# A change to a kernel

A Trainium2 kernel in Tile for eight cores. Each change is traced through the code before it is run; then its result is given, and at the end why.

## The inputs

From the reference program:

~~~python
kernel_name = 'mk_conv_preact_d1_conv_nchw64_6bfd1a'
_drawn_inputs = setup_float32
def setup_float32(seed: int = 0):
    np.random.seed(seed)
    _w = jnp.asarray
    def _rec_inputs():
        import jax
        import jax.numpy as jnp
        _gk = jax.random.key(0)
        x = -0.000125 + 0.9999 * jax.random.normal(jax.random.fold_in(_gk, 1), (32, 64, 128, 128), jnp.float32)
        return x
    x = _rec_inputs()
    def _L0_conv_setup():
        import jax, jax.numpy as jnp
        import numpy as np
        B, CIN, COUT = (32, 64, 64)
        H = W = 128
        N_HEADS = 4
        MODES_X, MODES_Y = (64, 512)
        MPX = MODES_X // N_HEADS
        MPY = MODES_Y // N_HEADS
        WY = MPY // 2 + 1
        key = jax.random.key(0)
        k1, k2, k3 = jax.random.split(key, 3)
        x = jax.random.normal(k1, (B, CIN, H, W), dtype=jnp.float32)
        weights_real = jax.random.normal(k2, (N_HEADS, CIN, COUT, MPX, WY), dtype=jnp.float32) * 0.01
        weights_imag = jax.random.normal(k3, (N_HEADS, CIN, COUT, MPX, WY), dtype=jnp.float32) * 0.01
        bias = jnp.zeros((COUT, 1, 1), dtype=jnp.float32)
        return {'x': x, 'weights_real': weights_real, 'weights_imag': weights_imag, 'bias': bias}
    _L0_conv_all = _L0_conv_setup()
    _L0_conv_in = {k: v for k, v in _L0_conv_all.items() if k in ('weights_real', 'weights_imag', 'bias', )}
    del _L0_conv_all
    return {
        "x": x,
        "L0_conv_weights_real": _L0_conv_in["weights_real"],
        "L0_conv_weights_imag": _L0_conv_in["weights_imag"],
        "L0_conv_bias": _L0_conv_in["bias"],
    }
def setup_float32(seed=0):
    import zlib
    import numpy as np
    out = dict(_drawn_inputs(seed))
    spreads = {'L0_conv_bias': (0.0, 0.1)}
    factors = {}
    for name, (base, spread) in spreads.items():
        noise = np.random.default_rng([zlib.crc32(name.encode()), seed]).standard_normal(out[name].shape)
        drawn = base * np.exp(spread * noise) if base else spread * noise
        out[name] = jnp.asarray(drawn.astype(out[name].dtype))
    for name, factor in factors.items():
        out[name] = (out[name] * factor).astype(out[name].dtype)
    return out
def setup_inputs():
    return {k: jnp.asarray(v).astype(jnp.bfloat16) for k, v in setup_float32(0).items()}
~~~

## The kernel

This version passes the check below.

~~~python
import numpy as np
import ml_dtypes
from concourse import mybir
from concourse.libnrt import PhysicalAddress, get_dma_mask_from_physical, logical_to_physical_core_id
DT = mybir.dt.bfloat16
F32 = mybir.dt.float32
ALU = mybir.AluOpType
ACTF = mybir.ActivationFunctionType
GROUPS = [list(range(8))]
NB = 4
OD, OC, OS, ON, OP, OT, OG, OH, NCST = 0, 256, 321, 386, 452, 580, 836, 964, 1092
def input_shard_spec():
    return {
        "x": (("core_a", "core_b", "hbm"), None, None, None),
        "L0_conv_weights_real": (("core_a", "core_b"), None, None, "hbm", None),
        "L0_conv_weights_imag": (("core_a", "core_b"), None, None, "hbm", None),
    }
def _constants():
    s = 1.0 / np.sqrt(128.0)
    n = np.arange(128)
    c = np.zeros((128, NCST), np.float64)
    kx = np.arange(64)
    for q in range(2):
        h = 2 * (n % 64) + q
        phi = 2 * np.pi * ((h[:, None] * kx[None, :]) % 128) / 128
        blk = np.stack([np.cos(phi), -np.sin(phi)], axis=-1)
        c[:, OD + 128 * q : OD + 128 * (q + 1)] = s * blk.reshape(128, 128)
    ky = np.arange(65)
    th = 2 * np.pi * ((n[:, None] * ky[None, :]) % 128) / 128
    C, S = np.cos(th), np.sin(th)
    C[:, 64], S[:, 64] = 0.0, (-1.0) ** n
    c[:, OC : OC + 65] = s * C
    c[:, OS : OS + 65] = s * S
    c[:, ON : ON + 65] = -s * C
    for i in range(64):
        c[64 + i, OP + i] = -1.0
        c[i, OP + 64 + i] = 1.0
    for r in range(128):
        c[r, OT + r] = 1.0
        if r % 2 == 1:
            c[r, OT + 128 + r - 1] = -1.0
        else:
            c[r, OT + 128 + r + 1] = 1.0
    k = np.arange(64)
    a = np.where(k == 0, 1.0, 2.0)
    c[0:64, OG : OG + 128] = s * a[:, None] * np.cos(2 * np.pi * ((k[:, None] * n[None, :]) % 128) / 128)
    k = np.arange(1, 64)
    c[64:127, OG : OG + 128] = s * 2.0 * np.sin(2 * np.pi * ((k[:, None] * n[None, :]) % 128) / 128)
    c[127, OG : OG + 128] = s * (-1.0) ** n
    for kk in range(128):
        kxh, R, g, cc = kk // 64, (kk // 8) % 8, (kk // 2) % 4, kk % 2
        kxx = 8 * R + 4 * kxh + g
        for q in range(2):
            h = 2 * np.arange(64) + q
            phi = 2 * np.pi * ((h * kxx) % 128) / 128
            c[kk, OH + 64 * q : OH + 64 * (q + 1)] = s * (np.cos(phi) if cc == 0 else -np.sin(phi))
    f = np.zeros((128, 193), np.float32)
    f[:, 0:128] = 1.0
    sel = ((n % 64) // 2)[:, None] == np.arange(32)[None, :]
    f[:, 128:160] = sel
    f[:, 160:192] = sel
    f[:, 192] = np.where(n < 64, 128.0, 0.0)
    return c.astype(ml_dtypes.bfloat16), f
def kernel(tc, ins, outs):
    nc = tc.nc
    Pool = mybir.EngineType.Pool
    x, wr, wi, bias = ins["x"], ins["L0_conv_weights_real"], ins["L0_conv_weights_imag"], ins["L0_conv_bias"]
    out = outs[0]
    cst_np, f_np = _constants()
    cst_d = nc.inline_tensor(cst_np, name="cst_d")
    f_d = nc.inline_tensor(f_np, name="f_d")
    pid = nc.sync.partition_id()
    def mm(o, l, r, start=True, stop=True):
        nc.tensor.matmul(o, l, r, start=start, stop=stop, skip_group_check=True)
    with (
        tc.sbuf_pool(name="one", bufs=1) as one,
        tc.sbuf_pool(name="two", bufs=2) as two,
        tc.sbuf_pool(name="xp", bufs=8) as xp,
        tc.psum_pool(name="ps", bufs=4) as pp,
    ):
        cst = one.tile([128, NCST], DT, name="cst")
        fst = one.tile([128, 193], F32, name="fst")
        bia = one.tile([1, 64], DT, name="bia")
        bia128 = one.tile([1, 64], DT, name="bia128")
        W = one.tile([128, 64, 8, 65], DT, name="W")
        Yr = one.tile([128, 2, 2, 65, 32], DT, name="Yr")
        lnd = one.tile([128, 3, 7168], DT, name="lnd")
        land = [lnd[:, i, :].rearrange("p (r c f) -> p r c f", r=7, c=4) for i in range(3)]
        early = lnd[:].rearrange("p a b -> p (a b)")[:, 7168:]
        nc.scalar.dma_start(out=cst[:], in_=cst_d[:, :])
        nc.scalar.dma_start(out=fst[:], in_=f_d[:, :])
        nc.scalar.dma_start(out=bia[:], in_=bias[:, :, :].rearrange("c a b -> (a b) c"))
        nc.vector.tensor_scalar_mul(bia128[:], bia[:], 128.0)
        xt = {}
        def load_x(b, t):
            xx = xp.tile([128, 8, 2, 128], DT, name="xx")
            nc.sync.dma_start(
                out=xx[:].rearrange("k i q w -> k i (q w)"),
                in_=x[b, 16 * t : 16 * t + 16].flatten().rearrange("(i k f) -> k i f", k=128, f=256),
            )
            xt[b, t] = xx
        def load_w(oh):
            for c, w in enumerate((wr, wi)):
                nc.sync.dma_start(
                    out=W[64 * c : 64 * c + 64, 32 * oh : 32 * oh + 32].rearrange("i o m f -> i (o m f)"),
                    in_=w[0, :, 32 * oh : 32 * oh + 32].rearrange("i o m f -> i (o m f)"),
                )
        def stage1(b, t, j, A, bst):
            xx = xt[b, t]
            for g in (j // 2, j // 2 + 1):
                nc.vector.bn_stats(bst[:, 4 * t + g, :], xx[:, 2 * g : 2 * g + 2].rearrange("k i q w -> k (q w) i"))
            ps = pp.tile([128, 2, 512], F32, name="ps")
            for i in range(4):
                for q in range(2):
                    for p in range(2):
                        mm(
                            ps[:, p, 128 * i : 128 * i + 128],
                            xx[64 * p : 64 * p + 64, j + i, q, :],
                            cst[64 * p : 64 * p + 64, OD + 128 * q : OD + 128 * q + 128],
                            start=q == 0,
                            stop=q == 1,
                        )
            ch = 8 * t + j
            dst = A.rearrange("w m (c p) -> w p c m", p=2)[:, :, ch : ch + 4, :]
            src = ps[:].rearrange("w p (i m) -> w p i m", i=4)
            if j == 0 and b == 0:
                nc.vector.tensor_copy(dst, src)
            else:
                nc.scalar.copy(dst, src)
        def stats(bst):
            T = two.tile([128, 2, 32], F32, name="T")
            v = bst[:].rearrange("p g (e s) -> p g e s", e=2)
            sq = T[:, 1, :].rearrange("p (g e) -> p g e", e=2)
            nc.vector.tensor_copy(T[:, 0, :].rearrange("p (g e) -> p g e", e=2), v[:, :, :, 1])
            nc.vector.tensor_tensor(sq, v[:, :, :, 1], v[:, :, :, 1], ALU.mult)
            nc.vector.scalar_tensor_tensor(sq, sq, 256.0, v[:, :, :, 2], ALU.mult, ALU.add)
            ps = pp.tile([128, 2, 512], F32, name="ps")
            mm(ps[:, 0, 0:64], fst[:, 0:128], T[:].rearrange("p s g -> p (s g)"))
            pr = two.tile([128, 2, 32], F32, name="pr")
            nc.vector.tensor_tensor(
                pr[:], ps[:, 0, 0:64].rearrange("p (s g) -> p s g", s=2),
                fst[:, 128:192].rearrange("p (s g) -> p s g", s=2), ALU.mult,
            )
            st = two.tile([128, 6], F32, name="st6")
            nc.vector.tensor_reduce(st[:, 0:2], pr[:], mybir.AxisListType.X, ALU.add)
            nc.vector.tensor_scalar_mul(st[:, 0:1], st[:, 0:1], 1.0 / 128.0)
            nc.vector.tensor_tensor(st[:, 2:3], st[:, 0:1], st[:, 0:1], ALU.mult)
            nc.vector.scalar_tensor_tensor(st[:, 3:4], st[:, 1:2], 1.0 / 32768.0, st[:, 2:3], ALU.mult, ALU.subtract)
            nc.vector.tensor_scalar(st[:, 3:4], st[:, 3:4], 0.0, 1e-5, ALU.max, ALU.add)
            nc.scalar.activation(st[:, 3:4], st[:, 3:4], ACTF.Sqrt)
            nc.vector.reciprocal(st[:, 4:5], st[:, 3:4])
            nc.vector.tensor_tensor(st[:, 5:6], st[:, 0:1], fst[:, 192:193], ALU.mult)
            return st
        def stage2(A, st, Xs, s):
            if True:
                ps = pp.tile([128, 2, 512], F32, name="ps")
                for k in range(8):
                    o = ps[:, k // 4, 65 * (k % 4) : 65 * (k % 4) + 65]
                    re, im = A[:, 2 * (8 * s + k), :], A[:, 2 * (8 * s + k) + 1, :]
                    mm(o[0:64], re, cst[:, OC : OC + 65], stop=False)
                    mm(o[64:128], re, cst[:, OS : OS + 65], stop=False)
                    mm(o[0:64], im, cst[:, OS : OS + 65], start=False)
                    mm(o[64:128], im, cst[:, ON : ON + 65], start=False)
                src = ps[:, :, 0:260]
                dst = Xs[:, s, :].rearrange("p (a f) -> p a f", a=2)
                if s % 2 == 0:
                    nc.scalar.mul(dst, src, st[:, 4:5])
                else:
                    nc.vector.tensor_scalar_mul(dst, src, st[:, 4:5])
                if s == 0:
                    nc.vector.tensor_scalar(
                        Xs[:, 0, 0:1], ps[:, 0, 0:1], st[:, 5:6], st[:, 4:5], ALU.subtract, ALU.mult
                    )
        def a2a1(Xs, Xm):
            with tc.collective(replica_groups=GROUPS, shared_outs=[Xm[:, 0]], sems=1, stream="a") as cc:
                inc = cc.remote_dma_broadcast_einops(
                    Xm[:, 0], Xs, remote_sem=cc.sems[0], rearrange="R p S f -> S p R f"
                )
                cc.wait_inc(cc.sems[0], inc, acquire=[Xm[:, 0]])
        def perm(Xm, i):
            src = Xm[:, 0].rearrange("p r f -> p (r f)")
            dst = Xm[:, 1].rearrange("p r f -> p (r f)")
            if True:
                ps = pp.tile([128, 2, 512], F32, name="ps")
                for j in range(2):
                    lo = 832 * i + 416 * j
                    mm(ps[:, j, 0:416], cst[:, OP : OP + 128], src[:, lo : lo + 416])
                d = dst[:, 832 * i : 832 * i + 832].rearrange("p (a f) -> p a f", a=2)
                if i % 2 == 0:
                    nc.scalar.copy(d, ps[:, :, 0:416])
                else:
                    nc.vector.tensor_copy(d, ps[:, :, 0:416])
        def mix(Xm, kxh, Ym, o0, on, k0):
            xv = Xm[:].rearrange("p c r (e f) -> p (c r e) f", e=2)
            kstep = 1024 // on
            if True:
                kn = min(kstep, 65 - k0)
                ps = pp.tile([128, 2, 512], F32, name="ps")
                psv = ps[:].rearrange("p a (k o) -> p (a k) o", o=on)
                for k in range(kn):
                    for g in range(4):
                        kx = 4 * kxh + g
                        mm(psv[32 * g : 32 * g + 32, k, :], xv[:, :, 65 * g + k0 + k], W[:, o0 : o0 + on, kx, k0 + k])
                a, b = o0 // 32, (o0 + on) // 32
                dst = Ym[:, a:b, k0 : k0 + kn, :]
                src = psv[:, 0:kn, :].rearrange("p k (a o) -> p a k o", o=32)
                if (k0 // kstep) % 2 == 0:
                    nc.vector.tensor_copy(dst, src)
                else:
                    nc.scalar.copy(dst, src)
        def a2a2(Ym, c, kxh, a, b):
            dst = Yr[64 * kxh : 64 * kxh + 64, c % 2, a:b].rearrange("p a k o -> p (a k o)")
            with tc.collective(replica_groups=GROUPS, shared_outs=[dst], sems=1, stream="a") as cc:
                inc = cc.remote_dma_broadcast_einops(
                    dst, Ym[kxh::2, a:b].rearrange("p a k o -> p (a k o)"), remote_sem=cc.sems[0],
                    rearrange="R (g c S) f -> S (R g c) f", sizes={"g": 4, "c": 2},
                )
                cc.wait_inc(cc.sems[0], inc, acquire=[dst])
        def inv_t(c, j):
            ps = pp.tile([128, 2, 512], F32, name="ps")
            for p in range(2):
                for i in range(4):
                    o = 2 * (4 * j + i) + p
                    for sg in range(2):
                        mm(
                            ps[64 * sg : 64 * sg + 64, p, 128 * i : 128 * i + 128],
                            Yr[:, c % 2, o // 32, sg : sg + 64, o % 32],
                            cst[:, OT + 128 * sg : OT + 128 * sg + 128],
                        )
            Yt = two.tile([128, 2, 4, 128], DT, name="Yt")
            nc.scalar.copy(Yt[:].rearrange("k p i m -> k p (i m)"), ps[:])
            bv = bia128[:].rearrange("a (f p) -> a p f", p=2)[:, :, 4 * j : 4 * j + 4]
            nc.vector.tensor_tensor(Yt[0:1, :, :, 0], Yt[0:1, :, :, 0], bv, ALU.add)
            return Yt
        def inv_w(Yt):
            ps = pp.tile([128, 2, 512], F32, name="ps")
            for p in range(2):
                for i in range(4):
                    mm(ps[:, p, 128 * i : 128 * i + 128], Yt[:, p, i, :], cst[:, OG : OG + 128])
            V = two.tile([128, 2, 512], DT, name="V")
            nc.scalar.copy(V[:], ps[:])
            return V
        def inv_h(c, j, V):
            ps = pp.tile([128, 2, 512], F32, name="ps")
            for q in range(2):
                for p in range(2):
                    mm(ps[64 * p : 64 * p + 64, q, :], cst[:, OH + 64 * q : OH + 64 * q + 64], V[:, p, :])
            ot = two.tile([128, 4, 2, 128], DT, name="ot")
            xx = xt[c, j // 2]
            jj = 4 * (j % 2)
            nc.vector.tensor_tensor(
                ot[:], ps[:].rearrange("h q (i w) -> h i q w", i=4), xx[:, jj : jj + 4], ALU.add
            )
            return ot
        def send(c, j, ot, n):
            ld = land[n % 3]
            with tc.collective(
                replica_groups=GROUPS, shared_outs=[ld], sems=1, stream=f"o{n % 2}", alternate_barrier_sems=True
            ) as cc:
                (sem,) = cc.sems
                for arm in tc.SwitchCoreId([Pool], n=128):
                    r = arm.logical % 8
                    tgt = logical_to_physical_core_id(arm.logical - r, arm.node_id_4)
                    if r == 0:
                        inc = 0
                        for q in range(1, 8):
                            src = logical_to_physical_core_id(arm.logical + q, arm.node_id_4)
                            inc += get_dma_mask_from_physical(src, tgt).bit_count()
                        cc.wait_entry_barrier(synchronizes=[])
                        cc.wait_inc(sem, inc, acquire=[ld])
                    else:
                        pa = PhysicalAddress.from_phys(tgt, node_id=arm.node_id_4)
                        cc.remote_dma(
                            ld[:, r - 1], ot[:].rearrange("h c q w -> h c (q w)"), remote_sem=sem,
                            pid=pa.pnc, routing_id=pa.rid,
                            dma_engine_mask=get_dma_mask_from_physical(arm.pa.phys, tgt),
                        )
            with tc.If(pid == 0):
                for r in range(8):
                    nc.sync.dma_start(
                        out=out[NB * r + c, 8 * j : 8 * j + 8].flatten().rearrange("(i k f) -> k i f", k=128, f=256),
                        in_=ot[:].rearrange("k i q w -> k i (q w)") if r == 0 else ld[:, r - 1],
                    )
        tiles = [(b, t) for b in range(NB) for t in range(4)]
        for bt in tiles[:4]:
            load_x(*bt)
        load_w(0)
        for bt in tiles[4:8]:
            load_x(*bt)
        nx = 8
        S = {}
        def s1(c, t, j):
            if t == 0 and j == 0:
                if c == 1:
                    S["A", c] = early[:, 0:8192].rearrange("p (m f) -> p m f", f=64)
                else:
                    S["A", c] = one.tile([128, 128, 64], DT, name="P", tag="P")[:]
                S["bst", c] = two.tile([128, 16, 6], F32, name="bst")
            stage1(c, t, j, S["A", c], S["bst", c])
        def s2(c, s):
            if s == 0:
                S["st", c] = stats(S["bst", c])
                if c == 1:
                    S["Xs", c] = early[:, 8192:12352].rearrange("p (s f) -> p s f", s=8)
                else:
                    S["Xs", c] = two.tile([128, 8, 520], DT, name="Q", tag="Q")[:]
            stage2(S["A", c], S["st", c], S["Xs", c], s)
        def ex1(c):
            S["Xm", c] = one.tile([128, 2, 8, 520], DT, name="Xm", tag="P")
            a2a1(S["Xs", c], S["Xm", c])
        def mx(c, kxh, k0):
            if k0 == 0:
                S["Ym", c, kxh] = two.tile([128, 2, 65, 32], DT, name="Ym", tag="Q")
            mix(S["Xm", c], kxh, S["Ym", c, kxh], 0, 64, k0)
            if k0 == 64:
                a2a2(S["Ym", c, kxh], c, kxh, 0, 2)
        def mx0(oh, kxh, k0):
            mix(S["Xm", 0], kxh, Ym0[kxh], 32 * oh, 32, k0)
            if k0 == 64:
                a2a2(Ym0[kxh], 0, kxh, oh, oh + 1)
        def steps(f, *args):
            return [lambda a=a: f(*a) for a in args]
        def front1(c):
            return steps(s1, *[(c, t, j) for t in range(4) for j in (0, 4)])
        def front2(c):
            return steps(s2, *[(c, s) for s in range(8)])
        def front3(c):
            p = [lambda i=i: perm(S["Xm", c], i) for i in range(5)]
            return p, steps(mx, *[(c, h, k) for h in range(2) for k in range(0, 65, 16)])
        def run(fs):
            for f in fs:
                f()
        run(front1(0))
        run(front2(0))
        ex1(0)
        nc.vector.tensor_copy(W[0:1, 32, 0, 0:1], S["Xm", 0][0:1, 0, 7, 519:520])
        nc.vector.tensor_copy(W[64:65, 32, 0, 0:1], S["Xm", 0][64:65, 0, 7, 519:520])
        load_w(1)
        for i in range(5):
            perm(S["Xm", 0], i)
        Ym0 = [two.tile([128, 2, 65, 32], DT, name="Ym", tag="Q") for _ in range(2)]
        run(steps(mx0, *[(0, h, k) for h in range(2) for k in (0, 32, 64)]))
        run(front1(1))
        run(front2(1))
        plan = {}
        for c in range(NB):
            for j in range(8):
                plan[c, j] = []
        plan[0, 0] = steps(mx0, *[(1, 0, k) for k in (0, 32, 64)])
        plan[0, 1] = steps(mx0, *[(1, 1, k) for k in (0, 32, 64)]) + [lambda: ex1(1)]
        for c in range(1, NB):
            if c > 1:
                f = front1(c)
                plan[c - 2, 6] += f[0:2]
                plan[c - 2, 7] += f[2:5]
                g = front2(c)
                plan[c - 1, 0] += f[5:8] + g[0:1]
                plan[c - 1, 1] += g[1:5]
                plan[c - 1, 2] += g[5:8] + [lambda c=c: ex1(c)]
            p, m = front3(c)
            plan[c - 1, 4] += p + m[0:2]
            plan[c - 1, 5] += m[2:9]
            plan[c - 1, 6] = m[9:10] + plan[c - 1, 6]
        V = inv_w(inv_t(0, 0))
        n = 0
        for c in range(NB):
            for j in range(8):
                todo = plan[c, j]
                k = len(todo)
                ot = inv_h(c, j, V)
                send(c, j, ot, n)
                n += 1
                if j % 2 == 1 and nx < 16:
                    load_x(*tiles[nx])
                    nx += 1
                run(todo[: k // 4])
                if n < 8 * NB:
                    Yt = inv_t(n // 8, n % 8)
                run(todo[k // 4 : k // 2])
                if n < 8 * NB:
                    V = inv_w(Yt)
                run(todo[k // 2 :])
~~~

## The check

Each version is built for the chip and then run in the instruction-level simulator with its race detector on. The run must end, and the outputs must be finite and agree with the reference within bounds. A version can fail by a data race, a semaphore race, a deadlock, NaN or inf, wrong values, a read of memory that it has not written, or a refusal by the build. The simulator fills memory that was never written with NaN and refuses most reads of bytes that still belong to an earlier tile. Tile gives a tile its slot at its first write; tiles of one tag take their slots in the order in which the code first writes them, while other ready work may be reordered; a deadlock over slots is found when the kernel is built.

## Change 1, to the kernel above

~~~diff
--- before.py
+++ after.py
@@ -75,7 +75,7 @@
     with (
         tc.sbuf_pool(name="one", bufs=1) as one,
         tc.sbuf_pool(name="two", bufs=2) as two,
-        tc.sbuf_pool(name="xp", bufs=8) as xp,
+        tc.sbuf_pool(name="xp", bufs=9) as xp,
         tc.psum_pool(name="ps", bufs=4) as pp,
     ):
         cst = one.tile([128, NCST], DT, name="cst")
@@ -83,14 +83,11 @@
         bia = one.tile([1, 64], DT, name="bia")
         bia128 = one.tile([1, 64], DT, name="bia128")
         W = one.tile([128, 64, 8, 65], DT, name="W")
-        Yr = one.tile([128, 2, 2, 65, 32], DT, name="Yr")
+        Yr = one.tile([128, 3, 65, 32], DT, name="Yr")
         lnd = one.tile([128, 3, 7168], DT, name="lnd")
         land = [lnd[:, i, :].rearrange("p (r c f) -> p r c f", r=7, c=4) for i in range(3)]
-        early = lnd[:].rearrange("p a b -> p (a b)")[:, 7168:]
         nc.scalar.dma_start(out=cst[:], in_=cst_d[:, :])
         nc.scalar.dma_start(out=fst[:], in_=f_d[:, :])
-        nc.scalar.dma_start(out=bia[:], in_=bias[:, :, :].rearrange("c a b -> (a b) c"))
-        nc.vector.tensor_scalar_mul(bia128[:], bia[:], 128.0)
         xt = {}
         def load_x(b, t):
             xx = xp.tile([128, 8, 2, 128], DT, name="xx")
@@ -99,11 +96,11 @@
                 in_=x[b, 16 * t : 16 * t + 16].flatten().rearrange("(i k f) -> k i f", k=128, f=256),
             )
             xt[b, t] = xx
-        def load_w(oh):
+        def load_w(a, b):
             for c, w in enumerate((wr, wi)):
                 nc.sync.dma_start(
-                    out=W[64 * c : 64 * c + 64, 32 * oh : 32 * oh + 32].rearrange("i o m f -> i (o m f)"),
-                    in_=w[0, :, 32 * oh : 32 * oh + 32].rearrange("i o m f -> i (o m f)"),
+                    out=W[64 * c : 64 * c + 64, 16 * a : 16 * b].rearrange("i o m f -> i (o m f)"),
+                    in_=w[0, :, 16 * a : 16 * b].rearrange("i o m f -> i (o m f)"),
                 )
         def stage1(b, t, j, A, bst):
             xx = xt[b, t]
@@ -123,7 +120,7 @@
             ch = 8 * t + j
             dst = A.rearrange("w m (c p) -> w p c m", p=2)[:, :, ch : ch + 4, :]
             src = ps[:].rearrange("w p (i m) -> w p i m", i=4)
-            if j == 0 and b == 0:
+            if b == 0 and (t, j) == (3, 4):
                 nc.vector.tensor_copy(dst, src)
             else:
                 nc.scalar.copy(dst, src)
@@ -208,14 +205,19 @@
                     nc.vector.tensor_copy(dst, src)
                 else:
                     nc.scalar.copy(dst, src)
-        def a2a2(Ym, c, kxh, a, b):
-            dst = Yr[64 * kxh : 64 * kxh + 64, c % 2, a:b].rearrange("p a k o -> p (a k o)")
-            with tc.collective(replica_groups=GROUPS, shared_outs=[dst], sems=1, stream="a") as cc:
-                inc = cc.remote_dma_broadcast_einops(
-                    dst, Ym[kxh::2, a:b].rearrange("p a k o -> p (a k o)"), remote_sem=cc.sems[0],
-                    rearrange="R (g c S) f -> S (R g c) f", sizes={"g": 4, "c": 2},
-                )
-                cc.wait_inc(cc.sems[0], inc, acquire=[dst])
+        def a2a2(Ym, c, ohs):
+            flat = "p k o -> p (k o)"
+            dsts = [Yr[:, (2 * c + oh) % 3].rearrange(flat) for oh in ohs]
+            with tc.collective(replica_groups=GROUPS, shared_outs=dsts, sems=len(ohs), stream="a") as cc:
+                incs = [0] * len(ohs)
+                for i, oh in enumerate(ohs):
+                    for kxh in range(2):
+                        incs[i] += cc.remote_dma_broadcast_einops(
+                            dsts[i][64 * kxh : 64 * kxh + 64], Ym[kxh][kxh::2, oh].rearrange(flat),
+                            remote_sem=cc.sems[i], rearrange="R (g c S) f -> S (R g c) f", sizes={"g": 4, "c": 2},
+                        )
+                for i in range(len(ohs)):
+                    cc.wait_inc(cc.sems[i], incs[i], acquire=[dsts[i]])
         def inv_t(c, j):
             ps = pp.tile([128, 2, 512], F32, name="ps")
             for p in range(2):
@@ -224,7 +226,7 @@
                     for sg in range(2):
                         mm(
                             ps[64 * sg : 64 * sg + 64, p, 128 * i : 128 * i + 128],
-                            Yr[:, c % 2, o // 32, sg : sg + 64, o % 32],
+                            Yr[:, (2 * c + o // 32) % 3, sg : sg + 64, o % 32],
                             cst[:, OT + 128 * sg : OT + 128 * sg + 128],
                         )
             Yt = two.tile([128, 2, 4, 128], DT, name="Yt")
@@ -284,26 +286,19 @@
         tiles = [(b, t) for b in range(NB) for t in range(4)]
         for bt in tiles[:4]:
             load_x(*bt)
-        load_w(0)
-        for bt in tiles[4:8]:
-            load_x(*bt)
-        nx = 8
+        load_w(0, 2)
+        nc.scalar.dma_start(out=bia[:], in_=bias[:, :, :].rearrange("c a b -> (a b) c"))
+        nx = 9
         S = {}
         def s1(c, t, j):
             if t == 0 and j == 0:
-                if c == 1:
-                    S["A", c] = early[:, 0:8192].rearrange("p (m f) -> p m f", f=64)
-                else:
-                    S["A", c] = one.tile([128, 128, 64], DT, name="P", tag="P")[:]
+                S["A", c] = one.tile([128, 128, 64], DT, name="P", tag="P")[:]
                 S["bst", c] = two.tile([128, 16, 6], F32, name="bst")
             stage1(c, t, j, S["A", c], S["bst", c])
         def s2(c, s):
             if s == 0:
                 S["st", c] = stats(S["bst", c])
-                if c == 1:
-                    S["Xs", c] = early[:, 8192:12352].rearrange("p (s f) -> p s f", s=8)
-                else:
-                    S["Xs", c] = two.tile([128, 8, 520], DT, name="Q", tag="Q")[:]
+                S["Xs", c] = two.tile([128, 8, 520], DT, name="Q", tag="Q")[:]
             stage2(S["A", c], S["st", c], S["Xs", c], s)
         def ex1(c):
             S["Xm", c] = one.tile([128, 2, 8, 520], DT, name="Xm", tag="P")
@@ -312,12 +307,12 @@
             if k0 == 0:
                 S["Ym", c, kxh] = two.tile([128, 2, 65, 32], DT, name="Ym", tag="Q")
             mix(S["Xm", c], kxh, S["Ym", c, kxh], 0, 64, k0)
-            if k0 == 64:
-                a2a2(S["Ym", c, kxh], c, kxh, 0, 2)
+            if k0 == 64 and kxh == 1:
+                a2a2([S["Ym", c, 0], S["Ym", c, 1]], c, [0, 1])
         def mx0(oh, kxh, k0):
             mix(S["Xm", 0], kxh, Ym0[kxh], 32 * oh, 32, k0)
-            if k0 == 64:
-                a2a2(Ym0[kxh], 0, kxh, oh, oh + 1)
+            if k0 == 64 and kxh == 1:
+                a2a2(Ym0, 0, [oh])
         def steps(f, *args):
             return [lambda a=a: f(*a) for a in args]
         def front1(c):
@@ -333,34 +328,46 @@
         run(front1(0))
         run(front2(0))
         ex1(0)
-        nc.vector.tensor_copy(W[0:1, 32, 0, 0:1], S["Xm", 0][0:1, 0, 7, 519:520])
-        nc.vector.tensor_copy(W[64:65, 32, 0, 0:1], S["Xm", 0][64:65, 0, 7, 519:520])
-        load_w(1)
+        for i in (0, 64):
+            nc.vector.tensor_copy(W[i : i + 1, 32, 0, 0:1], S["Xm", 0][i : i + 1, 0, 7, 519:520])
+        load_w(2, 3)
+        nc.vector.tensor_scalar_mul(bia128[:], bia[:], 128.0)
         for i in range(5):
             perm(S["Xm", 0], i)
         Ym0 = [two.tile([128, 2, 65, 32], DT, name="Ym", tag="Q") for _ in range(2)]
         run(steps(mx0, *[(0, h, k) for h in range(2) for k in (0, 32, 64)]))
-        run(front1(1))
-        run(front2(1))
+        for i in (0, 64):
+            nc.vector.tensor_copy(W[i : i + 1, 48, 0, 0:1], Yr[i : i + 1, 0, 64, 31:32])
+        load_w(3, 4)
+        for bt in tiles[4:9]:
+            load_x(*bt)
         plan = {}
-        for c in range(NB):
+        for c in range(-1, NB):
             for j in range(8):
                 plan[c, j] = []
         plan[0, 0] = steps(mx0, *[(1, 0, k) for k in (0, 32, 64)])
-        plan[0, 1] = steps(mx0, *[(1, 1, k) for k in (0, 32, 64)]) + [lambda: ex1(1)]
-        for c in range(1, NB):
-            if c > 1:
-                f = front1(c)
-                plan[c - 2, 6] += f[0:2]
-                plan[c - 2, 7] += f[2:5]
-                g = front2(c)
-                plan[c - 1, 0] += f[5:8] + g[0:1]
-                plan[c - 1, 1] += g[1:5]
-                plan[c - 1, 2] += g[5:8] + [lambda c=c: ex1(c)]
-            p, m = front3(c)
-            plan[c - 1, 4] += p + m[0:2]
-            plan[c - 1, 5] += m[2:9]
-            plan[c - 1, 6] = m[9:10] + plan[c - 1, 6]
+        plan[0, 1] = steps(mx0, *[(1, 1, k) for k in (0, 32, 64)])
+        f, g, (p, m) = front1(1), front2(1), front3(1)
+        plan[0, 2] = f[0:6]
+        plan[0, 3] = f[6:8] + g[0:4]
+        plan[0, 4] = g[4:8] + [lambda: ex1(1)]
+        plan[0, 6] = p + m[0:5]
+        plan[0, 7] = m[5:10]
+        for c in range(2, NB):
+            f, g, (p, m) = front1(c), front2(c), front3(c)
+            if c == 2:
+                plan[0, 7] += f[0:2]
+                plan[1, 0] += f[2:6]
+                plan[1, 1] += f[6:8] + g[0:3]
+                plan[1, 2] += g[3:8] + [lambda c=c: ex1(c)]
+            else:
+                plan[c - 2, 5] += f[0:4]
+                plan[c - 2, 6] += f[4:6]
+                plan[c - 2, 7] += f[6:8] + g[0:2]
+                plan[c - 1, 0] += g[2:8] + [lambda c=c: ex1(c)]
+            e = 4 if c == 2 else 3
+            plan[c - 1, e] += p + m[0:3]
+            plan[c - 1, e + 1] += m[3:10]
         V = inv_w(inv_t(0, 0))
         n = 0
         for c in range(NB):
~~~

### Trace

1. The diff in order.
 - `xp` bufs goes from 8 to 9.
 - `Yr` goes from `[128, 2, 2, 65, 32]` to `[128, 3, 65, 32]`. The `early` alias on `lnd` is dropped. The bias load and its scaling move later.
 - `load_w(a, b)` counts in 16 output channels.
 - `stage1`: VectorE evacuates only (3, 4) of batch 0.
 - `a2a2` now sends both kx halves in one collective, one semaphore per `oh`, into ring slot `(2 * c + oh) % 3`. `inv_t` reads by the same ring index.
 - The prologue loads four x tiles and W 0:32; `nx = 9`.
 - A and Xs of batch 1 move to tags P and Q.
 - `mx` and `mx0` call `a2a2` only when `kxh == 1`.
 - A second W marker write is added, on row 48. Batch 1's front moves into the main loop, and `plan` is rewritten.

2. Space. Yr was 2·2·65·32·2 = 16640 bytes per partition and is now 3·65·32·2 = 12480. One more xx adds 8·2·128·2 = 4096. The net change is −64 bytes. P and Q keep maxima of 16640 and 8320. It fits.

3. W loads. `load_w(0, 2)` fills rows 0:32, `load_w(2, 3)` fills 32:48 and `load_w(3, 4)` fills 48:64. `mx0(0, ...)` reads 0:32 and `mx0(1, ...)` reads 32:64, after all three. The marker into `W[i, 48, 0, 0]` reads `Yr[i, 0, 64, 31]` at partitions 0 and 64. Slot 0 is written by `a2a2(Ym0, 0, [0])`, called at mx0(0, 1, 64), just before. The later load overwrites the marker. Each copy has a single input and a one-partition start at 0 or 64, so it is legal.

4. Bias. `bia` is loaded on the scalar queue before `tensor_scalar_mul(bia128...)`, and `bia128` is first read in `inv_t(0, 0)`, later still. This closes.

5. x tiles. Tiles 0..8 take nine slots before the loop. Tile 9 is loaded at (0, 1), after `inv_h(0, 1)`, the last reader of (0, 0). Tiles 10, 11 and 12 load at (0, 3), (0, 5), (0, 7), and 13, 14, 15 at (1, 1), (1, 3), (1, 5).
 - Batch 2: f[0:2] at (0, 7) needs tile 8; f[2:6] at (1, 0) needs 9 and 10; f[6:8] at (1, 1) needs 11. All are present.
 - Batch 3: f[0:4] at (1, 5) needs 12 and 13; f[4:6] at (1, 6) needs 14; f[6:8] at (1, 7) needs 15. All are present.

6. Tag P, one slot. Is Xm0 dead before A1 is written? Its last reader is mx0(1, 1, 64) in `plan[0, 1]`, and A1 starts in `plan[0, 2]`. A1 ends with g[7] in `plan[0, 4]`, and ex1(1) follows. Xm1 ends at m[9] in `plan[0, 7]`, and A2 starts at f[0], appended behind it. Xm2 ends in `plan[1, 5]` at m[9], and A3's f[0:4] is appended after it because the c = 2 trip ran first. No cycle.

7. Tag Q, two slots. The order is Xs0, Ym0[0], Ym0[1], Xs1, then the two Ym of batch 1, and so on. Holding both Ym0 until `a2a2(Ym0, 0, [1])` in `plan[0, 1]` is harmless, since Xs1 starts at g[0] in `plan[0, 3]`. Batch 1's pair is sent at m[9], and Xs2 starts in `plan[1, 1]`. Xs3 starts in `plan[1, 7]`, after batch 2's send in `plan[1, 5]`. No slot deadlock.

8. The ring as writer over old readers. (c, oh) maps as 0:(0, 1), 1:(2, 0), 2:(1, 2), 3:(0, 1).
 - Batch 1's send overwrites slot 0, last read by inv_t(0, 3).
 - Batch 2's send in `plan[1, 5]` overwrites slot 1 (read up to inv_t(0, 7)) and slot 2 (read up to inv_t(1, 3)).
 - Batch 3's send in `plan[2, 4]` overwrites slot 0 (up to inv_t(1, 7)) and slot 1, whose last reader inv_t(2, 3) is issued in trip (2, 2).
 Nothing live is overwritten in code order. `shared_outs` and `acquire` name the slots.

9. The ring as reader: does each `inv_t` follow the send that fills its slot? In the loop, `n += 1` comes before `Yt = inv_t(n // 8, n % 8)`, which sits between `run(todo[: k // 4])` and `run(todo[k // 4 : k // 2])`. So trip (c, 7) already reads batch c + 1.
 - inv_t(0, 0) reads slot 0, sent before the loop.
 - inv_t(0, 4) is issued in trip (0, 3) and reads slot 1, sent in `plan[0, 1]`.
 - inv_t(2, 0) is in trip (1, 7), with the send in `plan[1, 5]`. inv_t(3, 0) is in trip (2, 7), with the send in `plan[2, 4]`.
 - inv_t(1, 0) is in trip (0, 7), where n becomes 8. Its slot is (2·1 + 0) % 3 = 2.

10. Trip (0, 7) by hand. `m` has ten entries; m[0:5] are kxh = 0 and m[5:10] are kxh = 1. `plan[0, 7] = m[5:10]` plus f[0:2] of batch 2 gives k = 7. `todo[:1]` runs m[5]. Then inv_t(1, 0) is traced. `todo[1:3]` runs m[6] and m[7]. `todo[3:]` runs m[8], m[9], f[0], f[1]. The call `a2a2([S["Ym", c, 0], S["Ym", c, 1]], c, [0, 1])` needs `k0 == 64 and kxh == 1`, which is m[9]. It is traced after inv_t(1, 0).

11. Could something else have filled slot 2? The only writers of `Yr` are `a2a2` calls. Earlier ones were batch 0's, into slots 0 and 1. No memset exists. Could the scheduler move the read behind the send? Dependencies follow the traced order: the matmul reading `Yr[:, 2, sg : sg + 64, o % 32]` comes first, so the later send is a write after that read and must wait for it. The old plan put batch 1's m[9] in `plan[0, 6]`, ahead of trip (0, 7); the new one does not.

12. Consequence. All eight channels (o = 0..7) of batch 1 in inv_t(1, 0) take unwritten SBUF bytes as the stationary operand. Those bytes are NaN in the simulator. Every core does this on every schedule.

13. Semaphores of `a2a2`: each `oh` has its own, `incs[i]` sums the two kxh sends into `dsts[i]`, and one wait expects that sum. The two halves are disjoint partitions 0:64 and 64:128. This closes.

14. Weighing. Slots, space, x loads and semaphores close. The certain fault is inv_t(1, 0) reading ring slot 2 before anything has written it. The first event is the read of never-written memory, so G stands ahead of E. Wrong ordering against the remote write is not a race, since the write is ordered behind the read.

Verdict before the run: it reads memory that it has not written, or goes out of bounds (chance of passing: 3 in 100).

### Result

The version read memory that it had not written, or went out of bounds.

~~~text
concourse.bass_interp.WorkerFailure: Worker process crashed during simulation: 1 (exit code 1), 2 (exit code 1), 3 (exit code 1), 4 (exit code 1), 5 (exit code 1), 6 (exit code 1), 7 (exit code 1), 8 (exit code 1)
Worker 1 raised RuntimeError: Attempt to read data for sbuf tensor Yr_113 (id: 11) accessed memory that's uninitialized
(The other workers' errors are in this exception's `raised`, and on stderr.)
~~~

## Trying a fix

Steps 9 to 12 found this: the message's `Yr_113` is `Yr`, which `inv_t(1, 0)` reads in ring slot 2 before `m[9]` sends it. The repair must trace `m[9]` before `inv_t(1, 0)`; later batches already send ahead of their `inv_t`.

~~~diff
--- before.py
+++ after.py
@@ -352,6 +352,6 @@
         plan[0, 3] = f[6:8] + g[0:4]
         plan[0, 4] = g[4:8] + [lambda: ex1(1)]
-        plan[0, 6] = p + m[0:5]
-        plan[0, 7] = m[5:10]
+        plan[0, 5] = p + m[0:3]
+        plan[0, 6] = m[3:10]
         for c in range(2, NB):
             f, g, (p, m) = front1(c), front2(c), front3(c)
~~~

`ex1(1)` in trip (0, 4) precedes `p`, and `m[9]` in trip (0, 6) now fills slots 2 and 0 before `inv_t(1, 0)`. Slot 0's last old reader, `inv_t(0, 3)`, is in trip (0, 2). `plan[0, 7]` keeps only batch 2's `f[0:2]`, behind the last read of Xm1, so tags P and Q keep their order and space is unchanged. The remaining risk is a fault in the merged collective that the crash hid. Chance of passing: 88 in 100.

The patched version passed the check.

The run confirms that the read of unwritten bytes of `Yr` is gone and that the rest of the change builds and passes; the patched version was not run on a chip. The patch cures the fault: `m[9]` is traced one trip before `inv_t(1, 0)`. It gives up the free trip (0, 5) between `ex1(1)` and the first `perm` of batch 1. By the code, `p` and all ten entries of `m` in `plan[0, 6]` would also send before `inv_t(1, 0)` and would keep that trip free; this was not tried.

## Why change 1 failed

The rule comes from `cc.wait_inc`: of the accesses of the `acquire=` buffers, it makes only those that come later in the code wait for the count. A read traced ahead of the send gets no wait from it, and the send is ordered behind that read instead. Moving the send up one trip puts the read under the wait.

Before the change, `plan[c - 1, 6] = m[9:10] + plan[c - 1, 6]` sent batch 1's last part a trip early.

A chip would be harmed (not run): the code shows stale SBUF bytes as the stationary operand for the first eight channels of batch 1.

The trace in hindsight. The forecast was right, and by the real cause. Step 9 placed inv_t(1, 0) in trip (0, 7), step 10 split the seven entries into 1, 2 and 4, and step 11 excluded any other writer of slot 2. These steps decide the case, and they hold.

The pass of the patched version shows in the simulator that the space, x-tile, tag and semaphore arrangements, which it keeps, build and run. It settles nothing about a chip. No second fault was named.

To carry over. When a change reschedules work in a software-pipelined loop, expand the trip where the consumer crosses to the next batch, slice by slice, and confirm that the call sending that batch is traced before the first read of its ring slot.
